# A change to a kernel

A Trainium2 kernel in raw Bass for eight cores. Each change is traced through the code before it is run; then its result is given, and at the end why.

## The inputs

From the reference program:

~~~python
kernel_name = 'mk_sandwich_d1_jaxref_2048_fb4429'
def setup_inputs(seed: int = 0):
    np.random.seed(seed)
    _w = jnp.asarray
    def _L0_attn_setup():
        import jax, jax.numpy as jnp
        import numpy as np
        DIM = 2048
        HEADS = 32
        WINDOW = 8
        B = 4
        N = 197
        def _local_mask(w, n):
            i = jnp.arange(n)[:, None]
            j = jnp.arange(n)[None, :]
            d = jnp.abs(i - j).astype(jnp.float32)
            in_win = (j >= i - w) & (j < i + w)
            return jnp.where(in_win, (w - d / 2.0) / w, 0.0)
        key = jax.random.key(seed)
        k1, k2, k3, k4 = jax.random.split(key, 4)
        x = jax.random.normal(k1, (B, N, DIM), dtype=jnp.float32)
        qkv_w = jax.random.normal(k2, (3 * DIM, DIM), dtype=jnp.float32) * 0.02
        proj_w = jax.random.normal(k3, (DIM, DIM), dtype=jnp.float32) * 0.02
        proj_b = jax.random.normal(k4, (DIM,), dtype=jnp.float32) * 0.02
        return {'x': x, 'qkv_w': qkv_w, 'proj_w': proj_w, 'proj_b': proj_b}
    _L0_attn_in = _L0_attn_setup()
    def _L0_ffn_setup():
        import jax, jax.numpy as jnp
        import numpy as np
        D_IN = 2048
        D_OUT = 2048
        EPS = 1e-05
        key = jax.random.key(seed)
        k_x, k_w = jax.random.split(key)
        x = jax.random.normal(k_x, (8, 2048, D_IN), dtype=jnp.float32)
        weight = jax.random.normal(k_w, (D_OUT, D_IN), dtype=jnp.float32)
        gamma = jnp.ones((D_OUT,), dtype=jnp.float32)
        beta = jnp.zeros((D_OUT,), dtype=jnp.float32)
        ln_weight = jnp.ones((D_IN,), dtype=jnp.float32)
        ln_bias = jnp.zeros((D_IN,), dtype=jnp.float32)
        return {'x': x, 'weight': weight, 'gamma': gamma, 'beta': beta, 'ln_weight': ln_weight, 'ln_bias': ln_bias}
    _L0_ffn_in = _L0_ffn_setup()
    _d = {
        "L0_attn_x": _L0_attn_in["x"],
        "L0_attn_qkv_w": _L0_attn_in["qkv_w"],
        "L0_attn_proj_w": _L0_attn_in["proj_w"],
        "L0_attn_proj_b": _L0_attn_in["proj_b"],
        "L0_ffn_weight": _L0_ffn_in["weight"],
        "L0_ffn_gamma": _L0_ffn_in["gamma"],
        "L0_ffn_beta": _L0_ffn_in["beta"],
        "L0_ffn_ln_weight": _L0_ffn_in["ln_weight"],
        "L0_ffn_ln_bias": _L0_ffn_in["ln_bias"],
    }
    _x0 = _d["L0_attn_x"]
    _d["L0_attn_x"] = jax.random.normal(jax.random.fold_in(jax.random.key(seed), 1), (1, 8192, 2048), dtype=_x0.dtype)
    del _x0
    return _d
~~~

## The kernel

This version passes the check below. Parts that the changes do not touch are left out, as marked.

~~~python
import numpy as np
import ml_dtypes
import concourse.bass as bass
import concourse.mybir as mybir
from concourse.bass_utils import run_bass_kernel_spmd
F32 = mybir.dt.float32
BF16 = mybir.dt.bfloat16
FP8 = mybir.dt.float8e4
U8 = mybir.dt.uint8
AF = mybir.ActivationFunctionType
ALU = mybir.AluOpType
AX = mybir.AxisListType
D = 2048
HD = 64
NCORES = 8
OWN = 1024
HALO = 8
NT = 8
TOK = OWN + 2 * HALO
# ... lines 20 to 22 left out
BAND = WRAP + 16
# ... lines 24 to 28 left out
NB = 512
HALFW = 8 * NB
FULLW = 16 * NB
VROW = 8 * 128
V_ITEMS = ([(0, vt) for vt in range(8)] + [(0, 8)] + [(1, vt) for vt in range(8)]
           + [(2, vt) for vt in range(8)] + [(2, 8)] + [(3, vt) for vt in range(8)])
STEPS = 64
ACT_APPLIES = (0, 5, 7)
LEAD = 1
FFN0 = 1 + NT - LEAD
# ... lines 39 to 44 stand in the diff
        self.sem = nc.alloc_semaphore(name)
        self.n = 0
    def on(self, inst):
        self.n += 1
        inst.then_inc(self.sem, 1)
        return self.n
def build_program():
    nc = bass.Bass("TRN2", target_bir_lowering=False)
    x_hbm = nc.dram_tensor("x_shard", [OWN + 2 * HALO, D], F32, kind="ExternalInput").ap()
    qk_strips = nc.dram_tensor("qk_strips", [32, 128, 16, 128], F32, kind="ExternalInput").ap()
    v_w = nc.dram_tensor("v_w", [4, 4, 128, 4 * NB], F32, kind="ExternalInput").ap()
    proj_wt = nc.dram_tensor("proj_wt", [4, 4, 128, 4 * NB], F32, kind="ExternalInput").ap()
# ... lines 57 to 65 left out
    def sem(name):
        return nc.alloc_semaphore(name)
    base = (nc.sbuf_base + 63) // 64 * 64
    at_small = base
    at_attn = at_small + 2624
# ... lines 71 to 74 left out
    at_f = at_v + 16 * VROW * 2
    size_f = 69760
    nc.alloc_sbuf_tensor("arena", [128, at_f + size_f - nc.sbuf_base], U8)
    def place(name, cols, dtype, at, rows=128):
        return nc.alloc_sbuf_tensor_at(name, [rows, cols], dtype, offset=at)
    ident = place("identb", 128, BF16, at_small)
    tst = place("tst", NT * 16, F32, at_small + 512)
    amaxc = place("amaxc", 32, F32, at_small + 1024)
    bnst = place("bnst", 9 * 24, F32, at_small + 1152)
    mv = place("mv", 9 * 4, F32, at_small + 2016)
    soft = place("soft", 48, F32, at_small + 2176)
    scalev = place("scalev", 1, F32, at_small + 2368)
    colmax = place("colmax", 1, F32, at_small + 2400)
    srow = place("srow", 1, F32, at_small + 2432, rows=1)
    epsv = place("epsv", 1, F32, at_small + 2464)
    eps2 = place("eps2", 1, F32, at_small + 2496)
# ... lines 91 to 98 stand in the diff
    xbuf4 = place("xbuf4", D, F32, at_f + 40960)
    xhalo = place("xhalo", D, F32, at_f + 51840, rows=2 * HALO)
    lnbf = place("lnbf", 2 * D, BF16, at_wp + 24576)
    lnT = place("lnT", 16 * TOK, BF16, at_lnT)
    VTOK = place("VTOK", 16 * VROW, BF16, at_v)
    Wf = place("Wf", 16 * VROW * 2, FP8, at_v)
    fwstage = place("fwstage", 2 * HS, F32, at_f)
    wbf = place("wbf", 4 * D, BF16, at_f + 8192)
# ... lines 107 to 109 left out
    VH = place("VH", D, BF16, at_f + 36352, rows=2 * HALO)
    wrapb = place("wrapb", NT * WRAP, BF16, at_f + 40448)
    KTz = place("KTz", 4 * TOK, BF16, at_f + 40960)
    vhal = place("vhal", NB, F32, at_f + 49280, rows=64)
# ... lines 114 to 120 left out
    junk = place("junk", D, BF16, at_f + 65536)
# ... lines 122 to 125 left out
    gam = place("gam", D, F32, at_wp)
    bet = place("bet", D, F32, at_wp + 8192)
# ... lines 128 to 130 left out
    xnT4 = attnT[:].rearrange("p (m c s) -> p m s c", c=128, s=4)
# ... lines 132 to 135 left out
    banks = [nc.alloc_psum_tensor(f"bank{i}", [128, NB], F32) for i in range(8)]
    vbanks = banks[0:4]
    tpx = [banks[4][:].bitcast(BF16), banks[5][:].bitcast(BF16)]
    qkbanks = banks[0:3]
    sbanks = banks[3:5]
    obanks = [banks[5], banks[6]]
    mbanks = [banks[7], banks[2], banks[0], banks[1], banks[3], banks[4], banks[5], banks[6]]
    ident_in_sem = sem("ident_in")
    consts = sem("consts")
    var_ready = sem("x_var_ready")
# ... lines 146 to 151 stand in the diff
    tx_v = sem("x_evacuated_v")
    tx_s = sem("x_evacuated_s")
    vq_in = [sem(f"v_w_quarter_in{i}") for i in range(4)]
    vw_in = [sem(f"v_w_in{ng}") for ng in range(1, 4)]
    tile_mm = sem("v_tile_mm")
    v_evv = sem("v_evacuated_v")
    v_evs = sem("v_evacuated_s")
    v_half = sem("v_halos_half_copied")
    d_clear = sem("d_cleared")
    vb_in = [sem(f"v_shifted_in{i}") for i in range(3)]
    def xs(u):
        slot = (u - 1) % 5
        if u == 0:
            return xhalo[:]
        return xbuf[:, slot * D:(slot + 1) * D] if slot < 3 else (xbuf3 if slot == 3 else xbuf4)[:]
    def x_rows(u):
        return 2 * HALO if u == 0 else 128
# ... lines 169 to 175 left out
    def x_evac(u, half):
        src = tpx[half].rearrange("p (k c) -> p k c", c=128)
        parts = [(0, 0, 8), (8, 8 + OWN, 8)] if u == 0 else [(0, 8 + 128 * (u - 1), 128)]
        return [(lnT3[:, half * 8:(half + 1) * 8, do:do + wd], src[:, :, so:so + wd]) for so, do, wd in parts]
    def v_evac(n):
        ng, vt = V_ITEMS[n]
# ... lines 182 to 199 left out
    centred = sem("centred")
# ... lines 201 to 241 left out
    def done_groups(G, half):
        return [n for n in range(5 * STEPS // 4) if step(G) and (16 * n + 15) // 10 == 2 * G + half]
# ... lines 244 to 246 left out
    def fw_strip(i):
        return ffn_wt[(i // 2) * 128:(i // 2 + 1) * 128, (i % 2) * HS:(i % 2 + 1) * HS]
    def fw_slot(i):
        return fwstage[:, (i % 2) * HS:(i % 2 + 1) * HS]
    def fw_sign(i):
        return Wf[:, (i // 2) * 2 * VROW + (i % 2) * HS:(i // 2) * 2 * VROW + (i % 2 + 1) * HS]
    lead = [("p", t_, ng) for t_, ng in ((0, 0), (0, 1), (1, 0), (1, 1), (2, 0), (2, 1), (0, 2), (1, 2), (2, 2), (0, 3))]
    rest = [("p", t_, ng) for t_ in range(LEAD, NT) for ng in range(4) if ("p", t_, ng) not in lead]
    ffn = [("f", t_, ng) for t_ in range(NT) for ng in range(4)]
    order = lead + rest + ffn
    gidx = {g: i for i, g in enumerate(order)}
    early = [(i, kc) for i in range(4) for kc in range(14)] + [(i, 14) for i in range(4)]
# ... lines 259 to 262 left out
    bank_mm = sem("t_bank_mm")
    evacd = sem("t_evacd")
# ... lines 265 to 283 left out
    y_in = [sem("t_y_in0"), sem("t_y_in1")]
    f_made = sem("t_f_made")
    last_made = sem("t_last_made")
    last_sq = sem("t_last_sq")
    last_y = sem("t_last_y")
    last_mean = sem("t_last_mean")
    last_centred = sem("t_last_centred")
    last_out = sem("t_last_out")
    f_sq = sem("t_f_sq")
    f_bias = sem("t_f_bias")
# ... lines 294 to 299 stand in the diff
    s_own = Count(nc, "s_own")
    def sc(t_, i, n=1):
        return tst[:, t_ * 16 + i:t_ * 16 + i + n]
    def at(t_):
        return abuf[:, (t_ % 3) * D:(t_ % 3 + 1) * D]
    def xb(t_):
        return xnb[:, (t_ % 2) * D:(t_ % 2 + 1) * D]
    def xt(t_):
# ... lines 308 to 312 left out
    def ft(t_):
        return fbuf[:, (t_ % 3) * D:(t_ % 3 + 1) * D]
    def yt(t_):
        return ybuf[:, (t_ % 2) * D:(t_ % 2 + 1) * D]
    def bank(i):
        return mbanks[i % NBANK][:]
    def block(ap, ng):
        return ap[:, ng * NB:(ng + 1) * NB]
# ... lines 321 to 323 left out
    def job(j):
        return 0 <= j < NT
    with nc.Block() as blk:
        @blk.sync
        def _(q):
            q.dma_start(out=xhalo[0:8, :], in_=x_hbm[0:8, :]).then_inc(x_in[0], 16)
            q.dma_start(out=xhalo[8:16, :], in_=x_hbm[OWN + HALO:OWN + 2 * HALO, :]).then_inc(x_in[0], 16)
# ... lines 331 to 341 left out
            def shift_v(ph):
                if ph >= 3:
                    q.wait_ge(o_mm, 2 * (ph - 2))
                done, to = vb_in[ph % 3], VB4[:, ph % 3]
                for a in range(4):
                    q.dma_start(out=to[32 * a + 16:32 * a + 32], in_=VTOK4[32 * a + 16:32 * a + 32, ph]).then_inc(done, 16)
                for a in range(3):
                    q.dma_start(out=to[32 * a:32 * a + 16], in_=VTOK4[32 * a + 32:32 * a + 48, ph]).then_inc(done, 16)
                q.dma_start(out=to[96:112, 0:7, :], in_=VTOK4[0:16, ph, 1:8, :]).then_inc(done, 16)
                q.dma_start(out=to[96:112, 7, :], in_=VH3[:, ph, :]).then_inc(done, 16)
# ... lines 352 to 364 left out
            def turn(j):
                q.wait_ge(xn_blk, j + 1)
                for a in range(2):
                    for b in range(4):
                        to, of = word_blocks(j, a, b)
                        q.dma_start(out=to, in_=of).then_inc(xn_low[j], 16)
            def load_y(t_):
                q.wait_ge(y_out, 16 * (t_ + 1))
                if t_ >= 2:
                    q.wait_ge(out_made, t_ - 1)
                q.dma_start(out=yt(t_), in_=y_hbm[128 * t_:128 * t_ + 128, :]).then_inc(y_in[t_ % 2], 16)
# ... lines 376 to 382 left out
            q.wait_ge(bank_mm, gidx[("p", NT - 1, 0)] + 1)
            q.dma_start(out=gam[:], in_=bias_bc[1]).then_inc(gb_in[0], 16)
            q.dma_start(out=bet[:], in_=bias_bc[2]).then_inc(gb_in[1], 16)
            turn(4)
            q.wait_ge(bank_mm, gidx[("p", NT - 1, 3)] + 1)
# ... lines 388 to 393 left out
            for t_ in range(3, NT):
                load_y(t_)
            for ng in range(4):
                q.wait_ge(out_made, NT + ng)
                q.dma_start(out=block(out_hbm[OWN - 128:OWN, :], ng), in_=block(ft(NT - 1), ng)).then_inc(last_out, 16)
            q.wait_ge(last_out, 64)
        @blk.gpsimd
        def _(g_):
# ... lines 402 to 408 stand in the diff
            def load_v(ng):
                g_.dma_start(out=vwbf[:, (ng % 2) * FULLW:(ng % 2 + 1) * FULLW].rearrange("p (q c) -> p q c", q=4),
                             in_=v_w[ng].rearrange("q p c -> p q c")).then_inc(vw_in[ng - 1], 16)
            def load_strip(n):
                if n >= 4:
                    g_.wait_ge(group_mm, 5 * (n // 2 - 1))
                g_.dma_start(out=wslot(n), in_=qk_strips[n // 2 + 16 * (n % 2)].rearrange("p k c -> p (k c)")
                             ).then_inc(qk_in[n % 4], 16)
            def load_proj(ng):
                g_.dma_start(out=Wp[:, ng * FULLW:(ng + 1) * FULLW].rearrange("p (q c) -> p q c", q=4),
                             in_=proj_wt[ng].rearrange("q p c -> p q c")).then_inc(wp_in[ng], 16)
            def wrap(H):
                g_.wait_ge(masked, H + 1)
                first = g_own.on(g_.tensor_add(ws4(H), ts4(H)[:, :, :, 0:WRAP], four(wrapb, H, WRAP)))
                g_.wait_ge(g_own.sem, first)
                g_.tensor_add(ws4(H)[:, :, :, 0:16], ws4(H)[:, :, :, 0:16], ts4(H)[:, :, :, WRAP:BAND]).then_inc(wrapped, 1)
# ... lines 425 to 437 left out
            g_.memset(Dm[:], 0.0).then_inc(d_clear, 1)
            g_.wait_ge(tile_mm, 9)
# ... lines 440 to 442 left out
            g_.wait_ge(tile_mm, 17)
# ... lines 444 to 448 left out
            g_.wait_ge(mask_in[1], 16)
            def centre(H):
                g_.wait_ge(maxed, H + 1)
                g_.tensor_add(ws3(H), ws3(H), each(neg_max(H))).then_inc(centred, 1)
            def norm(H):
                g_.wait_ge(recip, H + 1)
                if H >= 2:
                    g_.wait_ge(turned, H - 1)
                g_.tensor_mul(pns(H).rearrange("p (u c) -> p u c", c=WRAP), ws3(H), each(rtotal(H))).then_inc(normed, 1)
# ... lines 458 to 467 left out
            g_.wait_ge(group_mm, 75)
            g_.dma_start(out=lnw[:], in_=lnwb_bc[0]).then_inc(lnp_in[0], 16)
            g_.dma_start(out=lnb[:], in_=lnwb_bc[1]).then_inc(lnp_in[1], 16)
            wrap(PAIRS - 2)
            centre(PAIRS - 2)
            g_.wait_ge(group_mm, 5 * STEPS // 4)
# ... lines 474 to 477 left out
            g_.dma_start(out=xre[:], in_=x_hbm[HALO:HALO + 128, :]).then_inc(xre_in, 16)
            centre(PAIRS - 1)
            norm(PAIRS - 1)
            def xn_high_blocks(c):
                g_.wait_ge(xn_blk, c + 1)
                for a in range(2, 4):
                    for b in range(4):
                        to, of = word_blocks(c, a, b)
                        g_.dma_start(out=to, in_=of).then_inc(xn_high[c], 16)
            def store_y(j):
                g_.dma_start(out=y_hbm[128 * j:128 * j + 128, :], in_=at(j)).then_inc(y_out, 16)
            for s_ in range(1, SLOTS + 1):
                j, c = s_ - 1, s_ - 2
                if job(j - 1):
                    g_.wait_ge(xre_in, 16 * min(j + 1, NT))
                    if j >= 2:
                        g_.wait_ge(y_out, 16 * (j - 1))
                    store_y(j - 1)
                if s_ == 3:
                    g_.wait_ge(col_max, 1)
                    g_.tensor_reduce(srow[0:1, :], colmax[:], axis=AX.C, op=ALU.max).then_inc(all_max, 1)
                if job(c):
                    xn_high_blocks(c)
                if job(j):
                    g_.wait_ge(y_made, j + 1)
                    if j + 1 < NT:
                        g_.dma_start(out=xre[:], in_=x_hbm[HALO + 128 * (j + 1):HALO + 128 * (j + 2), :]
                                     ).then_inc(xre_in, 16)
                u = s_ - FFN0 - 1
                if 0 <= u < NT - 1:
                    g_.wait_ge(out_made, u + 1)
                    g_.dma_start(out=out_hbm[128 * u:128 * u + 128, :], in_=ft(u)).then_inc(out_done[u % 3], 16)
            for i in range(3):
                g_.wait_ge(out_done[i], 16 * len(range(i, NT - 1, 3)))
        @blk.tensor
        def _(t):
            def x_transposes(u):
                t.wait_ge(*x_applied(u))
                rows = x_rows(u)
                for half in range(2):
                    if u:
                        t.wait_ge(tx_v if half == 0 else tx_s, u)
                    for k8 in range(8):
                        kc = half * 8 + k8
                        last = t.transpose(tpx[half][:, k8 * 128:k8 * 128 + rows],
                                           ls(u)[0:rows, kc * 128:(kc + 1) * 128], ident[0:rows, 0:rows])
                    last.then_inc(half_tx, 1)
# ... lines 525 to 527 left out
            def v_part(n, i):
                v_tile(n, 4 * i, 4 * i + 4)
            def v_tile(n, k0, k1):
# ... lines 531 to 539 left out
                for kc in range(k0, k1):
                    last = t.matmul(vbanks[n % 4][:], lnT[:, kc * TOK + 128 * vt:kc * TOK + 128 * vt + 128],
                                    vwbf[:, (ng % 2) * FULLW + kc * NB:(ng % 2) * FULLW + (kc + 1) * NB],
                                    start=(kc == 0), stop=(kc == 15))
                if k1 == 16:
                    last.then_inc(tile_mm, 1)
            def v_halos(n):
# ... lines 547 to 551 left out
                for k8 in range(8):
                    for q in range(4):
                        kc = q // 2 * 8 + k8
                        last = t.matmul(vbanks[n % 4][32 * q:32 * q + 2 * HALO, :],
                                        lnT[:, kc * TOK + OWN:kc * TOK + OWN + 2 * HALO],
                                        vwbf[:, (q % 2) * FULLW + kc * NB:(q % 2) * FULLW + (kc + 1) * NB],
                                        start=(k8 == 0), stop=(k8 == 7))
                last.then_inc(tile_mm, 1)
            def qk(n0, n1):
                for n in range(n0, n1):
                    gg, kc = divmod(n, 16)
                    ph, gi = divmod(gg, 5)
                    is_k, c0, wd = groups[gi]
                    if kc == 0:
# ... lines 566 to 575 left out
                    last = t.matmul(qkbanks[gg % 3][:, 0:wd],
                                    wslot(2 * ph + is_k)[:, kc * 128:(kc + 1) * 128],
                                    lnT[:, kc * TOK + c0:kc * TOK + c0 + wd],
                                    start=(kc == 0), stop=(kc == 15))
                    if kc == 15:
                        last.then_inc(group_mm, 1)
            def scores_ready(H):
# ... lines 583 to 587 left out
                elif H == 0:
                    t.wait_ge(*v_evacuated(31))
            def scores(H):
                ph, b0 = H // 2, 4 * (H % 2)
                for i in range(4):
                    for a in range(4):
                        c0 = 128 * (b0 + i) + 32 * a
                        last = t.matmul(sbanks[H % 2][32 * a:32 * a + 32, 2 * BAND * i:2 * BAND * (i + 1)],
                                        qt(ph)[:, c0:c0 + 32], ktz(ph)[:, :, c0:c0 + BAND], start=True, stop=True)
                last.then_inc(score_mm, 1)
# ... lines 598 to 604 left out
            def values(H):
# ... lines 606 to 608 left out
                for i in range(4):
                    b = 4 * (H % 2) + i
                    for half, rows in ((0, VTOK4[:, ph, b, :]), (1, VB4[:, ph % 3, b, :])):
                        for h in range(2):
                            last = t.matmul(out[64 * h:64 * h + 64, i, :, 16 * half:16 * half + 16],
                                            rows[:, 64 * h:64 * h + 64],
                                            probs[:, :, 2 * i + h, 16 * half:16 * half + 16], start=True, stop=True)
                last.then_inc(o_mm, 1)
            def tail_mm(i, k0, k1):
                stage, t_, ng = order[i]
                for kc in range(k0, k1):
                    if i < 5 and kc in (0, 14, 15):
                        t.wait_ge(o_ev, 2 * max(kc + 1, 14))
                    if kc == 0:
                        if stage == "p" and t_ < 3:
                            t.wait_ge(wp_in[ng], 16)
                        if i >= NBANK:
                            t.wait_ge(evacd, i - NBANK + 1)
                        elif i == 1 or i == 3:
                            t.wait_ge(k_ev, 45 + k_through[i + 1])
                        elif i == 2:
                            t.wait_ge(q_ev, 32)
                        elif i == 7:
                            t.wait_ge(o_ev, PAIRS)
                        elif i == 4 or i == 5:
                            t.wait_ge(masked, PAIRS + i - 5)
                        elif i == 6:
                            t.wait_ge(o_ev, PAIRS - 1)
                    rhs = (Wp[:, (ng * 16 + kc) * NB:(ng * 16 + kc + 1) * NB] if stage == "p"
                           else Wf[:, kc * 2 * VROW + ng * NB:kc * 2 * VROW + (ng + 1) * NB])
                    lhs = attnT4[:, t_, kc, :] if stage == "p" else xnT4[:, 4 * t_ + kc // 4, kc % 4, :]
                    last = t.matmul(bank(i), lhs, rhs,
# ... lines 641 to 651 stand in the diff
            v_part(1, 1)
            v_part(2, 0)
            v_part(2, 1)
            x_transposes(4)
            v_part(0, 2)
            v_part(1, 2)
            v_part(2, 2)
            v_part(3, 0)
            v_part(3, 1)
            x_transposes(5)
            v_part(3, 2)
            v_part(0, 3)
            v_part(1, 3)
            v_part(2, 3)
            x_transposes(6)
            v_part(3, 3)
            v_tile(4, 0, 16)
            v_part(5, 0)
            v_part(5, 1)
            x_transposes(7)
            v_part(5, 2)
            v_part(5, 3)
            v_part(6, 0)
            x_transposes(8)
            v_part(6, 1)
            v_part(6, 2)
            v_part(7, 0)
            v_part(6, 3)
            v_part(7, 1)
            v_part(7, 2)
            v_part(7, 3)
# ... lines 683 to 710 left out
            def fill(n0, n1):
                for i, kc in early[n0:n1]:
                    tail_mm(i, kc, kc + 1)
# ... lines 714 to 729 left out
                tail_mm(i, 15, 16)
            for i in range(5, len(lead)):
                tail_mm(i, 0, 16)
            for s_ in range(1, SLOTS):
                stage, t_ = ("p", s_ - 1 + LEAD) if s_ < FFN0 else ("f", s_ - FFN0)
                if s_ == FFN0:
                    t.wait_ge(signed, 32)
                if stage == "f":
# ... lines 738 to 744 stand in the diff
            def x_copy(u):
                s.wait_ge(half_tx, 2 * u + 2)
                for dst, src in x_evac(u, 1):
                    last = s.copy(dst, src)
                last.then_inc(tx_s, 1)
            def v_copy(n):
                s.wait_ge(tile_mm, n + 1)
                if V_ITEMS[n][1] == 8:
                    if n > 8:
                        s.wait_ge(*v_evacuated(8))
                    for i in range(2):
                        s.copy(vhal[32 * i:32 * i + 2 * HALO, :],
                               vbanks[n % 4][64 + 32 * i:64 + 32 * i + 2 * HALO, :]).then_inc(v_half, 1)
# ... lines 758 to 760 left out
            def qk_copy(gg):
                ph, gi = divmod(gg, 5)
                is_k, c0, wd = groups[gi]
# ... lines 764 to 766 left out
                if is_k:
                    s.copy(ktz(ph)[0:64, 0, c0:c0 + wd], qkbanks[gg % 3][0:64, 0:wd])
                    s.copy(ktz(ph)[64:128, 1, c0:c0 + wd], qkbanks[gg % 3][64:128, 0:wd]).then_inc(k_ev, 1)
                else:
                    s.copy(qt(ph)[:, c0 - 8:c0 - 8 + wd], qkbanks[gg % 3][:, 0:wd]).then_inc(q_ev, 1)
# ... lines 772 to 776 left out
            def rstd(dst, src, n, ready, eps, scale=1.0):
                s.wait_ge(ready, n)
                s.wait_ge(s_own.sem, s_own.on(s.activation(dst, src, AF.Ln, bias=eps[:], scale=scale)))
# ... lines 780 to 782 left out
            def x_apply(u):
                rows = x_rows(u)
                s.wait_ge(var_ready, u + 1)
                s.wait_ge(s_own.sem, s_own.on(s.activation(mvc(u, 2)[0:rows], mvc(u, 1)[0:rows], AF.Ln,
                                                          bias=epsv[0:rows, :])))
                s.wait_ge(s_own.sem, s_own.on(s.activation(mvc(u, 2)[0:rows], mvc(u, 2)[0:rows], AF.Exp, scale=-0.5)))
                s.wait_ge(s_own.sem, s_own.on(s.activation(mvc(u, 3)[0:rows], mvc(u, 0)[0:rows], AF.Identity,
                                                          scale=mvc(u, 2)[0:rows])))
                if u >= 2:
                    s.wait_ge(half_tx, 2 * (u - 2) + 2)
                s.activation(ls(u)[0:rows, :], xs(u), AF.Identity, scale=mvc(u, 2)[0:rows],
                             bias=mvc(u, 3)[0:rows]).then_inc(applied_s, 1)
            s.wait_ge(consts, 3)
            s.activation(warm[:], warm[:], AF.Exp)
# ... lines 797 to 804 stand in the diff
            x_rstd(4)
            x_copy(4)
            x_apply(5)
            x_copy(5)
            x_rstd(6)
            v_copy(1)
            x_copy(6)
            v_copy(3)
            x_apply(7)
            x_rstd(8)
            x_copy(7)
            v_copy(5)
            x_copy(8)
# ... lines 818 to 822 left out
            def expo(H):
                s.wait_ge(centred, H + 1)
# ... lines 825 to 850 left out
            for n, strips in lead_strips.items():
                s.wait_ge(evacd, n + 1)
                for i in strips:
                    sign(i)
            for s_ in range(1, SLOTS + 1):
                todo = list(tail_strips(s_))
                j, u = s_ - 1, s_ - FFN0 - 1
                if job(j):
                    s.wait_ge(evacd, gidx[("p", j, 3)] + 1)
                    if j:
                        s.wait_ge(y_sq, j)
                    s.activation(junk[:], at(j), AF.Square, accum_out=sc(j, 4)).then_inc(a_sq, 1)
                if s_ == FFN0:
                    s.wait_ge(max_in, 16)
                    s.wait_ge(gb_in[0], 16)
                    s.activation(gam[:], gam[:], AF.Identity, scale=scalev[:]).then_inc(gam_scaled, 1)
                if 0 <= u < NT - 1:
                    s.wait_ge(f_made, u + 1)
                    if job(j):
                        s.wait_ge(a_sq, j + 1)
                    elif j == NT:
# ... lines 872 to 874 left out
                    s.activation(junk[:], ft(u), AF.Square, accum_out=sc(u, 14)).then_inc(f_sq, 1)
                if job(j):
# ... lines 877 to 879 left out
                if 0 <= u < NT - 1:
                    rstd(sc(u, 14), sc(u, 14), u + 1, f_var, epsv).then_inc(f_rstd, 1)
                    s.wait_ge(f_bias, u + 1)
                    s.activation(ft(u), ft(u), AF.Identity, bias=sc(u, 15), scale=sc(u, 14)).then_inc(f_normed, 1)
                if u == NT - 2:
                    s.wait_ge(f_sq, NT - 1)
                    for ng in range(4):
                        if ng == 3:
# ... lines 888 to 904 stand in the diff
                    s.wait_ge(y_made, j + 1)
                    s.wait_ge(a_sq, j + 1)
                    if job(u):
                        s.wait_ge(f_sq, u + 1)
                    s.activation(junk[:], at(j), AF.Square, accum_out=sc(j, 10)).then_inc(y_sq, 1)
                    rstd(sc(j, 12), sc(j, 12), j + 1, y_var, eps2, 1.0 + EPS).then_inc(y_rstd, 1)
        @blk.vector
        def _(v):
            def then(inst):
# ... lines 914 to 921 stand in the diff
                if u not in ACT_APPLIES:
                    v.bn_aggr(mvc(u, 0, 2)[0:rows], bnst[0:rows, 24 * u:24 * u + 24]).then_inc(var_ready, 1)
                    return
                then(v.bn_aggr(mvc(u, 0, 2)[0:rows], bnst[0:rows, 24 * u:24 * u + 24]))
                v.tensor_scalar(mvc(u, 0)[0:rows], mvc(u, 0)[0:rows], -1.0, None, ALU.mult).then_inc(var_ready, 1)
            def x_apply(u):
                if u >= 2:
                    v.wait_ge(half_tx, 2 * (u - 2) + 2)
                v.wait_ge(rstd_ready, len([i for i in range(u + 1) if i not in ACT_APPLIES]))
                v.tensor_scalar(ls(u), xs(u), mvc(u, 0), mvc(u, 2), ALU.subtract, ALU.mult).then_inc(applied_v, 1)
            def x_copy(u):
                v.wait_ge(half_tx, 2 * u + 1)
                for dst, src in x_evac(u, 0):
                    last = v.tensor_copy(dst, src)
                last.then_inc(tx_v, 1)
            def v_copy(n):
                ng, vt = V_ITEMS[n]
                v.wait_ge(tile_mm, n + 1)
                if vt == 8:
                    for i in range(2):
                        v.wait_ge(v_half, 2 * (n // 16) + i + 1)
                        rows = slice(32 * i, 32 * i + 2 * HALO)
                        last = v.tensor_add(VH[:, (ng + i) * NB:(ng + i + 1) * NB], vbanks[n % 4][rows, :], vhal[rows, :])
                    last.then_inc(v_evv, 1)
# ... lines 946 to 953 left out
                             four(maskm, H, BAND)).then_inc(masked, 1)
            def amax(i):
                v.wait_ge(fw_in[i % 2], 16 * (i // 2 + 1))
                v.reduce_max(amaxc[:, i:i + 1], fw_slot(i), axis=AX.X,
                             apply_absolute_value=True).then_inc(amaxed, 1)
            v.memset(epsv[:], EPS).then_inc(consts, 1)
            v.memset(eps2[:], EPS * EPS).then_inc(consts, 1)
            v.memset(warm[:], 0.0).then_inc(consts, 1)
# ... lines 962 to 972 stand in the diff
            x_copy(3)
            x_apply(4)
            x_stats(5)
            x_copy(4)
            x_stats(6)
            x_copy(5)
            x_apply(6)
# ... lines 980 to 982 left out
            x_copy(6)
            x_stats(8)
            v_copy(4)
            x_copy(7)
            x_apply(8)
            x_copy(8)
# ... lines 989 to 995 left out
            def top(H):
                v.wait_ge(wrapped, H + 1)
                v.reduce_max(neg_max(H), ws3(H), axis=AX.X, negate=True).then_inc(maxed, 1)
            def sums(H):
                v.wait_ge(exped, H + 1)
                then(v.reduce_sum(total(H), ws3(H), axis=AX.X))
                v.reciprocal(rtotal(H), total(H)).then_inc(recip, 1)
            def turn(H):
# ... lines 1004 to 1006 left out
                for a in range(4):
                    rows = slice(32 * a, 32 * a + 32)
                    last = v.transpose(dm(H)[rows, 256 * a:256 * a + 256], pns(H)[rows, :])
                last.then_inc(turned, 1)
# ... lines 1011 to 1031 left out
            def evac(t_, ng):
                i = gidx[("p", t_, ng)]
                v.wait_ge(bank_mm, i + 1)
                v.scalar_tensor_tensor(at(t_)[:, ng * NB:(ng + 1) * NB], bank(i), 1.0,
                                       projb[:, ng * NB:(ng + 1) * NB], ALU.mult, ALU.add,
                                       accum_out=sc(t_, ng)).then_inc(evacd, 1)
            def evac_ffn(t_, ng):
                i = gidx[("f", t_, ng)]
                if ng == 0 and t_ >= 3:
                    v.wait_ge(out_done[t_ % 3], 16 * (t_ // 3))
                v.wait_ge(bank_mm, i + 1)
                v.tensor_mul(ft(t_)[:, ng * NB:(ng + 1) * NB], bank(i),
                             gam[:, ng * NB:(ng + 1) * NB]).then_inc(evacd, 1)
            def stats_of(total_, squares, mean, var, sq_sem, n, var_sem):
                then(v.tensor_scalar(mean, total_, 1.0 / D, None, ALU.mult))
                then(v.tensor_mul(total_, mean, mean))
                v.wait_ge(sq_sem, n)
                v.tensor_scalar(var, squares, 1.0 / D, total_, ALU.mult, ALU.subtract).then_inc(var_sem, 1)
            v.wait_ge(projb_in, 16)
            for n, (stage, t_, ng) in enumerate(lead):
                evac(t_, ng)
                for i in lead_strips.get(n, ()):
                    amax(i)
            v.wait_ge(lnp_in[0], 16)
            v.wait_ge(lnp_in[1], 16)
            for s_ in range(1, SLOTS + 1):
                j, c, u, p = s_ - 1, s_ - 2, s_ - FFN0, s_ - FFN0 - 1
                def take(ng):
                    if s_ < FFN0:
                        if ng == 0 and s_ >= 3:
# ... lines 1062 to 1073 stand in the diff
                if job(c):
                    v.wait_ge(y_sq, c + 1)
                    then(v.scalar_tensor_tensor(ymid[:], at(c), sc(c, 11), lnw[:], ALU.subtract, ALU.mult))
                    v.wait_ge(y_rstd, c + 1)
                    v.scalar_tensor_tensor(xb(c), ymid[:], sc(c, 12), lnb[:], ALU.mult, ALU.add).then_inc(xn_made, 1)
                    if c == 0:
                        v.wait_ge(signed, 32)
                        v.wait_ge(amaxed, 32)
# ... lines 1082 to 1085 left out
                    v.transpose(xt(c).bitcast(F32).rearrange("p (k q s) -> p k s q", q=32, s=2),
                                xb(c).bitcast(F32).rearrange("p (k s q) -> p k s q", s=2, q=32)).then_inc(xn_blk, 1)
                if s_ == FFN0:
                    v.wait_ge(gam_scaled, 1)
                    v.wait_ge(gb_in[1], 16)
                if job(j):
                    v.wait_ge(evacd, gidx[("p", j, 3)] + 1)
                    then(v.reduce_sum(sc(j, 9), sc(j, 0, 4), axis=AX.X))
# ... lines 1094 to 1103 stand in the diff
                    v.wait_ge(v_own.sem, square)
                    then(v.tensor_scalar(fin[:, 10:11], fin[:, 14:15], 1.0 / D, EPS, ALU.mult, ALU.add))
                    v.scalar_tensor_tensor(fin[:, 12:13], fin[:, 9:10], -1.0 / (D * D), fin[:, 10:11],
# ... lines 1107 to 1121 stand in the diff
                if job(p):
                    v.wait_ge(f_made, p + 1)
                    stats_of(sc(p, 13), sc(p, 14), sc(p, 15), sc(p, 14), f_sq, p + 1, f_var)
                if job(j):
                    v.wait_ge(a_rstd, j + 1)
                    v.tensor_mul(sc(j, 8), sc(j, 5), sc(j, 7))
                    v.wait_ge(xre_in, 16 * (j + 1))
                    v.wait_ge(a_sq, j + 1)
                    v.scalar_tensor_tensor(at(j), at(j), sc(j, 7), xre[:], ALU.mult, ALU.add,
# ... lines 1131 to 1152 stand in the diff
                if 0 <= u < NT - 1:
# ... lines 1154 to 1160 stand in the diff
def column_blocks(w):
    return np.ascontiguousarray(w.T.reshape(4, 4, 128, 4, NB).transpose(3, 0, 2, 1, 4).reshape(4, 4, 128, 4 * NB))
def _host_prep(L0_attn_x, L0_attn_qkv_w, L0_attn_proj_w, L0_attn_proj_b,
               L0_ffn_weight, L0_ffn_gamma, L0_ffn_beta, L0_ffn_ln_weight,
               L0_ffn_ln_bias):
    bf = ml_dtypes.bfloat16
    x = np.ascontiguousarray(np.asarray(L0_attn_x, dtype=np.float32)[0])
    qkv_w = np.asarray(L0_attn_qkv_w, dtype=np.float32)
# ... lines 1169 to 1185 left out
    xp = np.zeros((SEQ + 2 * HALO, D), np.float32)
    xp[HALO:HALO + SEQ] = x
    x_shards = [np.ascontiguousarray(xp[c * OWN: c * OWN + OWN + 2 * HALO])
# ... lines 1189 to 1217 left out
def kernel(**inputs):
# ... lines 1219 to 1223 left out
    out = np.concatenate([np.asarray(res.results[c]["out"]) for c in range(NCORES)], axis=0)
    return out.reshape(1, SEQ, D).astype(np.float32)
~~~

## The check

Each version is built for the chip and then run in the instruction-level simulator with its race detector on. The run must end, and the outputs must be finite and agree with the reference within bounds. A version can fail by a data race, a semaphore race, a deadlock, NaN or inf, wrong values, a read of memory that it has not written, or a refusal by the build. The simulator fills memory that was never written with NaN and refuses most reads of bytes that still belong to an earlier tile.

## Change 1, to the kernel above

~~~diff
--- before.py
+++ after.py
@@ -39,6 +39,7 @@
 SLOTS = FFN0 + NT
 NBANK = 8
 HS = 1024
+HALFB = NB // 2
 ATT_STRIPS = 27
 class Count:
     def __init__(self, nc, name):
@@ -91,8 +92,8 @@
     attnT = place("attnT", 16 * OWN, BF16, at_attn)
     vwbf = place("vwbf", 2 * FULLW, BF16, at_attn)
     projb = place("projb", D, F32, at_lnp)
-    warm = place("warm", 1, F32, at_small + 2592)
-    fin = place("fin", 16, F32, at_small + 2528)
+    warm = place("warm", 1, F32, at_small + 256)
+    fin = place("fin", 20, F32, at_small + 2528)
     Wp = place("Wp", 4 * FULLW, BF16, at_wp)
     xbuf = place("xbuf", 3 * D, F32, at_wp)
     xbuf3 = place("xbuf3", D, F32, at_f)
@@ -146,6 +147,7 @@
     padded = sem("padded")
     x_in = [sem(f"x_in{u}") for u in range(9)]
     rstd_ready = sem("x_rstd_ready")
+    x_half_in = {u: sem(f"x_first_half_in{u}") for u in (1, NT)}
     applied_v = sem("x_applied_v")
     applied_s = sem("x_applied_s")
     half_tx = sem("x_half_transposed")
@@ -294,6 +296,7 @@
     f_normed = sem("t_f_normed")
     out_made = sem("t_out_made")
     gam_scaled = sem("t_gam_scaled")
+    last_half = sem("t_last_bank_half_mm")
     out_done = [sem(f"t_out_done{i}") for i in range(3)]
     v_own = Count(nc, "v_own")
     g_own = Count(nc, "g_own")
@@ -402,7 +405,12 @@
             def load_x(u):
                 if u >= 6:
                     g_.wait_ge(*x_applied(u - 5))
-                g_.dma_start(out=xs(u), in_=x_hbm[HALO + 128 * (u - 1):HALO + 128 * u, :]).then_inc(x_in[u], 16)
+                rows = x_hbm[HALO + 128 * (u - 1):HALO + 128 * u, :]
+                if u in x_half_in:
+                    g_.dma_start(out=xs(u)[:, 0:HS], in_=rows[:, 0:HS]).then_inc(x_half_in[u], 16)
+                    g_.dma_start(out=xs(u)[:, HS:D], in_=rows[:, HS:D]).then_inc(x_in[u], 16)
+                else:
+                    g_.dma_start(out=xs(u), in_=rows).then_inc(x_in[u], 16)
             def load_quarter(i):
                 c0 = i * 4 * NB
                 g_.dma_start(out=vwbf[:, c0:c0 + 4 * NB], in_=v_w[0, i]).then_inc(vq_in[i], 16)
@@ -641,11 +649,20 @@
                                     start=(kc == 0), stop=(kc == 15))
                 if k1 == 16:
                     last.then_inc(bank_mm, 1)
+            def last_group():
+                i, t_ = len(order) - 1, NT - 1
+                t.wait_ge(evacd, i - NBANK + 1)
+                for half, done in ((0, last_half), (1, bank_mm)):
+                    for kc in range(16):
+                        c0 = kc * 2 * VROW + 3 * NB + HALFB * half
+                        last = t.matmul(bank(i)[:, HALFB * half:HALFB * (half + 1)], xnT4[:, 4 * t_ + kc // 4, kc % 4, :],
+                                        Wf[:, c0:c0 + HALFB], start=(kc == 0), stop=(kc == 15))
+                    last.then_inc(done, 1)
             t.wait_ge(ident_in_sem, 16)
             x_transposes(0)
             x_transposes(1)
+            v_part(0, 0)
             x_transposes(2)
-            v_part(0, 0)
             x_transposes(3)
             v_part(1, 0)
             v_part(0, 1)
@@ -738,7 +755,9 @@
                     t.wait_ge(xn_low[t_], 128)
                     t.wait_ge(xn_high[t_], 128)
                 for ng in range(4):
-                    if gidx[(stage, t_, ng)] >= len(lead):
+                    if s_ == SLOTS - 1 and ng == 3:
+                        last_group()
+                    elif gidx[(stage, t_, ng)] >= len(lead):
                         tail_mm(gidx[(stage, t_, ng)], 0, 16)
         @blk.scalar
         def _(s):
@@ -797,8 +816,8 @@
             x_apply(0)
             x_copy(0)
             x_rstd(1)
+            x_copy(1)
             x_rstd(2)
-            x_copy(1)
             x_rstd(3)
             x_copy(2)
             x_copy(3)
@@ -888,17 +907,23 @@
                             s.wait_ge(y_in[(NT - 1) % 2], 16 * ((NT - 1) // 2 + 1))
                             s.activation(yt(NT - 1), yt(NT - 1), AF.Identity, bias=sc(NT - 1, 8), scale=-1.0
                                          ).then_inc(last_y, 1)
-                        s.wait_ge(last_made, ng + 1)
-                        s.activation(block(junk, ng), block(ft(NT - 1), ng), AF.Square,
-                                     accum_out=fin[:, 4 + ng:5 + ng]).then_inc(last_sq, 1)
+                        if ng < 3:
+                            s.wait_ge(last_made, ng + 1)
+                            s.activation(block(junk, ng), block(ft(NT - 1), ng), AF.Square,
+                                         accum_out=fin[:, ng:ng + 1]).then_inc(last_sq, 1)
+                    for half, to in ((0, 3), (1, 7)):
+                        cols = slice(3 * NB + HALFB * half, 3 * NB + HALFB * (half + 1))
+                        s.wait_ge(last_made, 4 + half)
+                        s.activation(junk[:, cols], ft(NT - 1)[:, cols], AF.Square,
+                                     accum_out=fin[:, to:to + 1]).then_inc(last_sq, 1)
                 if u == NT - 1:
-                    s.wait_ge(last_sq, 4)
+                    s.wait_ge(last_sq, 5)
                     s.wait_ge(f_var, NT)
                     s.wait_ge(s_own.sem, s_own.on(s.activation(fin[:, 11:12], fin[:, 7:8], AF.Ln, bias=fin[:, 12:13],
                                                               scale=1.0 / D)))
                     s.activation(fin[:, 11:12], fin[:, 11:12], AF.Exp, scale=-0.5).then_inc(f_rstd, 1)
                     s.wait_ge(last_mean, 1)
-                    for ng in (2, 3):
+                    for ng in (1, 2, 3):
                         s.activation(block(ft(u), ng), block(ft(u), ng), AF.Identity,
                                      bias=fin[:, 13:14]).then_inc(last_centred, 1)
                 if job(j):
@@ -914,8 +939,13 @@
                 v.wait_ge(v_own.sem, v_own.on(inst))
             def x_stats(u):
                 rows = x_rows(u)
-                v.wait_ge(x_in[u], 32 if u == 0 else 16)
+                if u in x_half_in:
+                    v.wait_ge(x_half_in[u], 16)
+                else:
+                    v.wait_ge(x_in[u], 32 if u == 0 else 16)
                 for c in range(4):
+                    if u in x_half_in and c == 2:
+                        v.wait_ge(x_in[u], 16)
                     done = v_own.on(v.bn_stats(bnst[0:rows, 24 * u + 6 * c:24 * u + 6 * c + 6],
                                                xs(u)[:, c * NB:(c + 1) * NB]))
                 v.wait_ge(v_own.sem, done)
@@ -962,11 +992,11 @@
             x_stats(0)
             x_stats(1)
             x_copy(0)
+            x_apply(1)
             x_stats(2)
-            x_apply(1)
+            x_copy(1)
             x_apply(2)
             x_stats(3)
-            x_copy(1)
             x_apply(3)
             x_copy(2)
             x_stats(4)
@@ -1062,12 +1092,20 @@
                             v.wait_ge(y_out, 16 * (s_ - 2))
                         if ("p", s_, ng) not in lead:
                             evac(s_, ng)
-                    elif s_ < SLOTS:
+                    elif s_ < SLOTS and not (u == NT - 1 and ng == 3):
                         evac_ffn(u, ng)
-                    if u == NT - 1:
+                    if u == NT - 1 and ng < 3:
                         v.wait_ge(evacd, gidx[("f", u, ng)] + 1)
                         v.scalar_tensor_tensor(block(ft(u), ng), block(ft(u), ng), 1.0, block(bet, ng), ALU.mult, ALU.add,
-                                               accum_out=fin[:, ng:ng + 1]).then_inc(last_made, 1)
+                                               accum_out=fin[:, 15 + ng:16 + ng]).then_inc(last_made, 1)
+                    elif u == NT - 1:
+                        for half, (done, n) in enumerate(((last_half, 1), (bank_mm, len(order)))):
+                            c0 = HALFB * half
+                            cols = slice(3 * NB + c0, 3 * NB + c0 + HALFB)
+                            v.wait_ge(done, n)
+                            then(v.tensor_mul(ft(u)[:, cols], bank(len(order) - 1)[:, c0:c0 + HALFB], gam[:, cols]))
+                            v.scalar_tensor_tensor(ft(u)[:, cols], ft(u)[:, cols], 1.0, bet[:, cols], ALU.mult, ALU.add,
+                                                   accum_out=fin[:, 18 + half:19 + half]).then_inc(last_made, 1)
                 if s_ == 2:
                     v.wait_ge(amaxed, 32)
                     v.reduce_max(colmax[:], amaxc[:, 0:32], axis=AX.X).then_inc(col_max, 1)
@@ -1094,10 +1132,10 @@
                     stats_of(sc(j, 9), sc(j, 4), sc(j, 5), sc(j, 6), a_sq, j + 1, a_var)
                 take(0)
                 if p == NT - 1:
-                    v.wait_ge(last_made, 4)
-                    summed = v_own.on(v.reduce_sum(fin[:, 8:9], fin[:, 0:4], axis=AX.X))
-                    v.wait_ge(last_sq, 3)
-                    part = v_own.on(v.reduce_sum(fin[:, 14:15], fin[:, 4:7], axis=AX.X))
+                    v.wait_ge(last_made, 5)
+                    summed = v_own.on(v.reduce_sum(fin[:, 8:9], fin[:, 15:20], axis=AX.X))
+                    v.wait_ge(last_sq, 4)
+                    part = v_own.on(v.reduce_sum(fin[:, 14:15], fin[:, 0:4], axis=AX.X))
                     v.wait_ge(v_own.sem, summed)
                     square = v_own.on(v.tensor_mul(fin[:, 9:10], fin[:, 8:9], fin[:, 8:9]))
                     v.wait_ge(v_own.sem, part)
@@ -1107,15 +1145,13 @@
                                            ALU.mult, ALU.add).then_inc(f_var, 1)
                     v.tensor_scalar(fin[:, 13:14], fin[:, 8:9], -1.0 / D, None, ALU.mult).then_inc(last_mean, 1)
                     v.wait_ge(last_mean, 1)
-                    v.wait_ge(last_sq, 4)
-                    for ng in (0, 1):
-                        centred = v_own.on(v.tensor_scalar(block(ft(p), ng), block(ft(p), ng), fin[:, 13:14], None, ALU.add))
-                    v.wait_ge(v_own.sem, centred)
+                    v.wait_ge(last_sq, 5)
+                    then(v.tensor_scalar(block(ft(p), 0), block(ft(p), 0), fin[:, 13:14], None, ALU.add))
                     v.wait_ge(f_rstd, NT)
                     v.wait_ge(last_y, 1)
                     for ng in range(4):
-                        if ng >= 2:
-                            v.wait_ge(last_centred, ng - 1)
+                        if ng:
+                            v.wait_ge(last_centred, ng)
                         v.scalar_tensor_tensor(block(ft(p), ng), block(ft(p), ng), fin[:, 11:12], block(yt(p), ng),
                                                ALU.mult, ALU.subtract).then_inc(out_made, 1)
                     continue
@@ -1131,22 +1167,28 @@
                                            accum_out=sc(j, 9)).then_inc(y_made, 1)
                 for i in tail_strips(s_):
                     amax(i)
-                take(1)
-                if job(p):
+                def bias():
                     v.wait_ge(f_rstd, p + 1)
                     then(v.tensor_mul(sc(p, 15), sc(p, 15), sc(p, 14)))
                     v.tensor_scalar(sc(p, 15), sc(p, 15), sc(p, 8), -1.0, ALU.add, ALU.mult).then_inc(f_bias, 1)
+                def residual():
+                    v.wait_ge(y_in[p % 2], 16 * (p // 2 + 1))
+                    v.wait_ge(f_normed, p + 1)
+                    v.tensor_add(ft(p), ft(p), yt(p)).then_inc(out_made, 1)
+                if u == NT - 1:
+                    bias()
+                take(1)
+                if u == NT - 1:
+                    residual()
+                if job(p) and u < NT - 1:
+                    bias()
                 take(2)
                 if job(j):
                     if s_ < FFN0 - 1:
                         take(3)
                     v.wait_ge(y_made, j + 1)
                     stats_of(sc(j, 9), sc(j, 10), sc(j, 11), sc(j, 12), y_sq, j + 1, y_var)
-                def residual():
-                    v.wait_ge(y_in[p % 2], 16 * (p // 2 + 1))
-                    v.wait_ge(f_normed, p + 1)
-                    v.tensor_add(ft(p), ft(p), yt(p)).then_inc(out_made, 1)
-                if job(p) and u == NT - 1:
+                if job(p) and NT - 3 <= u < NT - 1:
                     residual()
                 if not (job(j) and s_ < FFN0 - 1):
                     take(3)
@@ -1154,7 +1196,7 @@
                     v.wait_ge(evacd, gidx[("f", u, 3)] + 1)
                     v.scalar_tensor_tensor(ft(u), ft(u), 1.0, bet[:], ALU.mult, ALU.add,
                                            accum_out=sc(u, 13)).then_inc(f_made, 1)
-                if job(p) and u < NT - 1:
+                if job(p) and u < NT - 3:
                     residual()
     return nc
 _NC_CACHE = {}
~~~

### Trace

1. Hunks, in the diff's order:
 - `HALFB` = 256.
 - `warm` moves to `at_small + 256`; `fin` grows from 16 to 20 columns.
 - New semaphores: `x_half_in` for u = 1 and 8, and `last_half`.
 - `load_x`: x tiles 1 and 8 arrive as two DMAs.
 - PE: new `last_group`, two 256-column groups in `bank(63)`; `v_part(0, 0)` moves ahead of `x_transposes(2)`; the last FFN slot calls `last_group`.
 - ACT: `x_copy(1)` moves ahead of `x_rstd(2)`; squares of the last tile go to `fin` 0, 1, 2, 3, 7; three blocks are centred on ACT.
 - DVE: split waits in `x_stats`; reordered start; split last evacuation; sums in `fin` 15..19; `bias` and `residual` move.

2. Space. `ident` is 128 bf16, bytes 0..255 of the small area. `warm` takes 256..259, and `tst` starts at 512. `fin` takes 2528..2607, inside the 2624 bytes, and no longer meets `warm`, which has left 2592. `eps2` ends at 2499. No overlap appears among the printed placements in the small area.

3. Split x loads. Does any bn_stats read columns before they land? For u = 1, `v.wait_ge(x_half_in[u], 16)` covers c = 0, 1 (columns 0..1023), and at c = 2 `v.wait_ge(x_in[u], 16)` covers the rest. Each DMA has its own semaphore, so neither fills the other's count. `x_apply(1)` and `x_apply(8)` follow both waits on DVE. For u = 8 both DMAs follow the wait on `x_applied(3)`, which frees the slot (7 % 5 = 2, that of u = 3). The calls of `load_x` are left out.

4. Can the new start order deadlock?
 - ACT: apply 0, copy 0, rstd 1, copy 1, rstd 2, rstd 3, copy 2.
 - DVE: stats 0, stats 1, copy 0, apply 1, stats 2, copy 1, apply 2, stats 3, apply 3, copy 2.
 - PE: transposes 0, transposes 1, `v_part(0,0)`, transposes 2.
 ACT copy 1 waits `half_tx` 4, which needs transposes 1. Those need DVE apply 1 (after rstd 1, issued earlier on ACT), `tx_v` 1 and `tx_s` 1, all earlier. DVE copy 1 waits `half_tx` 3, met by the same transposes. `v_part(0,0)` reads token columns 0..127, written by copies 0 and 1, and neither copy needs transposes 2. Rstd 2 then follows copy 1, and apply 2 follows rstd 2. Apply 3 rewrites the `lnbf` slot of u = 1 after `half_tx` 4. No cycle closes. The waits inside `v_tile` are left out.

5. Indices of the tail. `FFN0` = 1 + 8 - 1 = 8, `SLOTS` = 16. `order` holds 10 + 22 + 32 = 64 groups. PE's last slot is `s_` = 15, t_ = 7; ng = 3 gives i = 63, which is `mbanks[7]`, `banks[6]`. `last_group` waits `evacd` 63 - 8 + 1 = 56, so the bank's earlier result (group 55) has been read. Its weight columns run from `kc * 4096/2`-style row offsets: `kc * 2 * VROW + 3 * NB + 256 * half`, width 256, matching the fourth block of `Wf`.

6. Does dropping the final `evacd` increment strand a wait? Group 63 is no longer counted. The waits on `evacd` for tile 7 are limited to ng < 3 (up to 63), and the full-tile wait `gidx[("f", u, 3)] + 1` is under `0 <= u < NT - 1`. PE's largest is 56. None needs 64.

7. Accumulation flags in the shared bank. Half 0 runs kc 0..15 with `start` at kc 0, then half 1 does the same. Half 1's `start` clears the written-bits of the whole 2 KiB bank, but the PSUM page of the Trainium skill says only bits are cleared, not data. Half 0 is already complete and receives no further matmul, so its sums remain. The values are right in this respect.

8. Who touches that bank while half 1 is being written? PE puts `last.then_inc(done, 1)` with `done = last_half` on half 0's sixteenth matmul, and goes straight on to half 1's sixteen matmuls into `bank(i)[:, 256:512]` with no wait between. DVE does `v.wait_ge(last_half, 1)` and then `v.tensor_mul(ft(u)[:, cols], bank(len(order) - 1)[:, c0:c0 + HALFB], gam[:, cols])` with c0 = 0. That reads columns 0..255 of `banks[6]` on all 128 partitions. Does anything keep the two apart? The byte ranges are disjoint, 0..1023 and 1024..2047, but 512 fp32 columns are one 2 KiB bank.

9. The rule for this pair: the PSUM page of the Trainium skill states that a TensorE write and a VectorE read in one bank and one 32-partition quadrant collide even at disjoint columns. The hardware does not arbitrate, and the reader mostly gets wrong data. Both operands here span all four quadrants, so no quadrant separates them.

10. How likely is the overlap? By the TensorE page of the Trainium skill a warm 256-column matmul takes about 109 ns from issue to issue, so half 1 occupies PE for about 1.7 us. DVE may reach the wait late, since it evacuates ng = 2 and adds `bet` first; if it were delayed beyond half 1 the two would not meet in time. Nothing enforces that, because the `bank_mm` wait for 64 stands only before the second half's read. The access pair is unordered on every schedule, and the purpose of the split is to overlap these two.

11. Statistics of the last tile. Sums go to 15, 16, 17, 18, 19, and `fin[:, 15:20]` is reduced after `last_made` 5. Squares go to 0, 1, 2, 3 and are reduced after `last_sq` 4; ACT makes them in that order. The fifth, `fin[:, 7:8]`, enters through the Ln with scale 1/D after `last_sq` 5. Every column is written before its read, and scratch columns 8..14 are clear of them.

12. Centring. ACT centres blocks 1, 2, 3 with three increments; DVE waits `last_centred` 1, 2, 3 at ng 1, 2, 3. Block 0 is centred on DVE after `last_sq` 5, so ACT's square has read it. The `then` around it orders the following read. `out_made` reaches 7 from the residuals and 8..11 here, as SP expects with `NT + ng`.

13. Moved `bias` and `residual`. At u = 7 (p = 6), `bias` waits `f_rstd` 7, which ACT makes after `f_var` 7, issued earlier by DVE. `residual` waits `f_normed` 7, after `f_bias` 7. ACT reaches its `last_made` waits only after that. At u = 5 and 6, residuals for p = 4 and 5 come before `take(3)`, and PE does not hold up ACT there. For u < 5 the old place remains, so each p is handled once. No cycle and no missed count.

14. Weighing. The start order, counts and `fin` layout hold. The one fault is in the last FFN group: DVE's read of half 0 and PE's writes of half 1 share `banks[6]` with no order between them. The forecast is a PSUM bank conflict, reported as a data race. The remaining doubt is whether the detector judges by bank or only by bytes, since the columns are disjoint.

Verdict before the run: it fails with a data race (chance of passing: 27 in 100).

### Result

The version failed with a data race.

~~~text
PsumBankConflict: PSUM bank conflict (core 0): DVE READ(bank6) and the earlier PE WRITE(bank6) both use PSUM bank 6, partitions 0-31, and nothing orders them: the earlier instruction is PE instruction #4064 and engine DVE is only synchronized with PE instructions through #4048.
Prior Instruction I-5569 :  PE Matmult out=[dt.float32@bank6_set+256:[[512, 128], [1, 256]]] in=[dt.float8e4@Wf_67_set+32512:[[32768, 128], [1, 256]], dt.bfloat16@attnT_54_set+15875:[[16384, 128], [4, 128]]] start_tensor_calc=False stop_tensor_calc=True tile_size=(128, 128) tile_position=(0, 0)  update:S[t_bank_mm]++1
Current Instruction I-7577 : DVE TensorTensor out=[dt.float32@fbuf_91_set+3584:[[6144, 128], [1, 256]]] in=[dt.float32@bank6_set:[[512, 128], [1, 256]], dt.float32@gam_89_set+1536:[[2048, 128], [1, 256]]] op=AluOpType.mult  update:S[v_own]++1
~~~

## Trying a fix

Step 8 found this: PE #4064 (I-5569) is half 1's last matmul into bank6+256, while DVE I-7577 reads bank6 columns 0..255, synchronized only through #4048, half 0's end. Half 1 needs another bank, whose earlier reader must be awaited.

~~~diff
--- before.py
+++ after.py
@@ -652,9 +652,9 @@
             def last_group():
                 i, t_ = len(order) - 1, NT - 1
-                t.wait_ge(evacd, i - NBANK + 1)
                 for half, done in ((0, last_half), (1, bank_mm)):
+                    t.wait_ge(evacd, i + half - NBANK + 1)
                     for kc in range(16):
                         c0 = kc * 2 * VROW + 3 * NB + HALFB * half
-                        last = t.matmul(bank(i)[:, HALFB * half:HALFB * (half + 1)], xnT4[:, 4 * t_ + kc // 4, kc % 4, :],
+                        last = t.matmul(bank(i + half)[:, HALFB * half:HALFB * (half + 1)], xnT4[:, 4 * t_ + kc // 4, kc % 4, :],
                                         Wf[:, c0:c0 + HALFB], start=(kc == 0), stop=(kc == 15))
                     last.then_inc(done, 1)
@@ -1104,5 +1104,5 @@
                             cols = slice(3 * NB + c0, 3 * NB + c0 + HALFB)
                             v.wait_ge(done, n)
-                            then(v.tensor_mul(ft(u)[:, cols], bank(len(order) - 1)[:, c0:c0 + HALFB], gam[:, cols]))
+                            then(v.tensor_mul(ft(u)[:, cols], bank(len(order) - 1 + half)[:, c0:c0 + HALFB], gam[:, cols]))
                             v.scalar_tensor_tensor(ft(u)[:, cols], ft(u)[:, cols], 1.0, bet[:, cols], ALU.mult, ALU.add,
                                                    accum_out=fin[:, 18 + half:19 + half]).then_inc(last_made, 1)
~~~

Half 1 moves to bank(64), which is banks[7]. Its last user is group 56, and the new wait for evacd 57 orders that group's DVE read first; DVE reaches that evacuation one slot earlier, so no cycle closes. Half 0 keeps banks[6], and DVE reads it while PE writes banks[7]. No later group takes either bank. The remaining risk is a second fault elsewhere in the change, hidden by the first. Chance of passing: 90 in 100.

The patched version passed the check.

The pass confirms that nothing else in the change failed the check once the halves had separate banks. It proves no hunk alone, and the patched version was not run on a chip. The patch cures the fault: DVE's early read stays, now in another bank than half 1's writes. It gives up nothing of the split; PE only waits for one more evacuation, `evacd` 57, before half 1. The printed lines show no other place to mend.

## Why change 1 failed

The deciding rule, from the PSUM page of the Trainium skill, is that PE and DVE must be ordered per bank and 32-partition quadrant, whichever columns they use. Before the change, tile 7's fourth block was one group, read only after `bank_mm`. On silicon an overlap in time would raise error 1004 and mostly give wrong reads, by that page. This kernel on a chip: not run.

The trace in hindsight. The forecast was right. Steps 8 and 9 decided it, and both hold. The result settles the doubt left in step 14: the detector judges by bank, since it reported disjoint columns. The pass of the patched version, which keeps the new start order, the `fin` layout and the moved `bias` and `residual`, agrees with steps 2 to 4, 6 and 11 to 13 as far as the check goes. Step 3 left the calls of `load_x` open and step 4 the waits inside `v_tile`, both on left-out lines.

To carry over. When a matmul group is split by columns so that VectorE can read the first part early, check that the parts lie in different PSUM banks, or that each later matmul into the shared bank is ordered with the read: either the read waits for the last of them, or they wait for the read. A part moved to another bank must also wait for that bank's earlier reader.
